# A change to a kernel

A Trainium2 kernel in Tile for eight cores. Each change is traced through the code before it is run; then its result is given, and at the end why.

## The inputs

From the reference program:

~~~python
kernel_name = 'mk_perceiver_d1_seqx_r4_b1bd10'
~~~

The reference program's inputs, by name, type and shape, before any split over the cores:

~~~text
x: bfloat16 [32, 64, 256]
ctx_1024: bfloat16 [32, 1601, 256]
L0_xattn_ws_w: bfloat16 [256, 4096]
L0_xattn_sa_wq: bfloat16 [256, 256]
L0_xattn_sa_wk: bfloat16 [256, 256]
L0_xattn_sa_wv: bfloat16 [256, 256]
L0_xattn_qa_q: bfloat16 [64, 256]
L0_xattn_qa_wk: bfloat16 [256, 256]
L0_xattn_qa_wv: bfloat16 [256, 256]
L0_xattn_mn_w: bfloat16 [64, 256]
L0_xattn_hn_w: bfloat16 [64, 256]
L0_attn_Wq: bfloat16 [256, 256]
L0_attn_bq: bfloat16 [256]
L0_attn_Wk1: bfloat16 [256, 256]
L0_attn_bk1: bfloat16 [256]
L0_attn_Wk2: bfloat16 [256, 256]
L0_attn_bk2: bfloat16 [256]
L0_attn_Wv1: bfloat16 [256, 256]
L0_attn_bv1: bfloat16 [256]
L0_attn_Wv2: bfloat16 [256, 256]
L0_attn_bv2: bfloat16 [256]
L0_attn_g1: bfloat16 [16]
L0_attn_g2: bfloat16 [16]
L0_attn_g3: bfloat16 [16]
L0_attn_g4: bfloat16 [16]
L0_attn_ln_g: bfloat16 [256]
L0_attn_ln_b: bfloat16 [256]
L0_attn_Wo: bfloat16 [256, 256]
L0_attn_bo: bfloat16 [256]
L0_ffn_router_weight: bfloat16 [8, 256]
L0_ffn_router_bias: bfloat16 [8]
L0_ffn_gate_up_proj: bfloat16 [8, 1024, 256]
L0_ffn_gate_up_proj_bias: bfloat16 [8, 1024]
L0_ffn_down_proj: bfloat16 [8, 256, 512]
L0_ffn_down_proj_bias: bfloat16 [8, 256]
~~~

## The kernel

This version passes the check below.

~~~python
import math
from contextlib import ExitStack
import concourse.bass as bass
import concourse.tile as tile
from concourse import mybir
BF = mybir.dt.bfloat16
F32 = mybir.dt.float32
AF = mybir.ActivationFunctionType
OP = mybir.AluOpType
AX = mybir.AxisListType
ALL8 = ("core_a", "core_b", "hbm")
GROUPS = [list(range(8))]
PRE = "L0_attn_"
def input_shard_spec():
    spec = {
        "x": (ALL8, None, None),
        "ctx_1024": (ALL8, None, None),
        "L0_xattn_ws_w": (None, ALL8),
        "L0_ffn_gate_up_proj": (ALL8, None, None),
        "L0_ffn_down_proj": (ALL8, None, None),
    }
    for w in ("Wq", "Wk1", "Wv1", "Wk2", "Wv2", "Wo"):
        spec[PRE + w] = (ALL8, None)
    return spec
class Pinned:
    def __init__(self, tc, eng):
        self.tc, self.eng, self.on = tc, eng, True
    def __getattr__(self, name):
        f = getattr(self.eng, name)
        def call(*a, **k):
            r = f(*a, **k)
            return self.tc.keep_in_program_order(r) if self.on and hasattr(r, "ins") else r
        return call
def kernel(tc, ins, outs):
    nc = tc.nc
    out = outs[0]
    G, SP = nc.gpsimd, nc.sync
    PE, V, A = Pinned(tc, nc.tensor), Pinned(tc, nc.vector), Pinned(tc, nc.scalar)
    GP = Pinned(tc, nc.gpsimd)
    NE = 3072
    O_DN = 2048
    NW = 1024
    NA = 384
    CH = ((0, 104), (104, 97))
    with (
        tc.tile_pool(name="const", bufs=1) as cp,
        tc.tile_pool(name="work", bufs=2) as wp,
        tc.tile_pool(name="ps", bufs=2, space=bass.MemoryType.PSUM) as pm,
        tc.tile_pool(name="chain", bufs=2, space=bass.MemoryType.PSUM) as pc,
        tc.tile_pool(name="pacc", bufs=2, space=bass.MemoryType.PSUM) as pa,
        tc.tile_pool(name="tp", bufs=2, space=bass.MemoryType.PSUM) as pt_,
    ):
        def T(shape, dt, name):
            return cp.tile(shape, dt, name=name)
        ph1 = ExitStack()
        p1 = ph1.enter_context(tc.tile_pool(name="ph1", bufs=1))
        early = ExitStack()
        ep = early.enter_context(tc.tile_pool(name="early", bufs=1))
        def T1(shape, dt, name):
            return p1.tile(shape, dt, name=name)
        def TE(shape, dt, name):
            return ep.tile(shape, dt, name=name)
        def mmps(name):
            return pm.tile([128, 512], F32, name=name, tag="mm")
        def chps(name):
            return pc.tile([128, 512], F32, name=name, tag="ch")
        def chtp(name):
            return pc.tile([128, 1024], BF, name=name, tag="ch")
        def accps(name):
            return pa.tile([128, 512], F32, name=name, tag="acc")
        def tpps(name):
            return pt_.tile([128, 1024], BF, name=name, tag="tp")
        A.preload_act_table_set("exp_and_others")
        ws = TE([128, 2, 512], BF, "ws")
        wkq = TE([128, 2, 256], BF, "wkq")
        wvq = TE([128, 2, 256], BF, "wvq")
        qaq = TE([64, 256], BF, "qaq")
        ctxn0 = T1([104, 4, 2048], BF, "ctxn0")
        ctxn1 = T1([97, 4, 2048], BF, "ctxn1")
        ctx = ins["ctx_1024"]
        def ld_ctx(eng, b):
            eng.dma_start(ctxn0[:, b, :], ctx[b, 0:832, :].rearrange("(n r) d -> n (r d)", r=8))
            eng.dma_start(ctxn1[0:96, b, :], ctx[b, 832:1600, :].rearrange("(n r) d -> n (r d)", r=8))
        wa = TE([128, 256], BF, "wa")
        wb = TE([64, 256], BF, "wb")
        gun = T1([128, 8, 256], BF, "gun")
        dnn = T1([128, 2, 512], BF, "dnn")
        xt = T([128, 2, 256], BF, "xt")
        mnw = T([128, 256], BF, "mnw")
        hnw = T([128, 256], BF, "hnw")
        NB = 1024 + 256 + 8
        brow = T([128, NB], BF, "brow")
        prow = T([128, 128], BF, "prow")
        gcol = T([16, 4], BF, "gcol")
        rwn = T([8, 256], BF, "rwn")
        dbn = T([8, 256], BF, "dbn")
        SP.dma_start(qaq[:], ins["L0_xattn_qa_q"][:, :])
        SP.dma_start(wkq[:], ins["L0_xattn_qa_wk"][:, :].rearrange("(a p) m -> p a m", p=128))
        SP.dma_start(ws[:], ins["L0_xattn_ws_w"][:, :].rearrange("(a p) m -> p a m", p=128))
        ld_ctx(SP, 0)
        SP.dma_start(ctxn1[96:97, :, 0:256], ctx[:, 1600, :].unsqueeze(0))
        ident = T([128, 128], BF, "ident")
        GP.memset(ident[:], 1.0)
        GP.affine_select(out=ident[:], in_=ident[:], compare_op=OP.is_equal, fill=0.0, base=0, pattern=[[-1, 128]], channel_multiplier=1)
        for i, w in enumerate(("Wq", "Wk1", "Wv1", "Wk2")):
            GP.dma_start(wa[32 * i:32 * i + 32, :], ins[PRE + w][:, :])
        for i, w in enumerate(("Wv2", "Wo")):
            GP.dma_start(wb[32 * i:32 * i + 32, :], ins[PRE + w][:, :])
        V.memset(prow[:], 0.0)
        A.dma_start(wvq[:], ins["L0_xattn_qa_wv"][:, :].rearrange("(a p) m -> p a m", p=128))
        for i in range(4):
            SP.dma_start(gcol[:, i:i + 1], ins[PRE + "g%d" % (i + 1)][:].unsqueeze(1))
        A.dma_start(prow[0:64, :], ins["L0_ffn_gate_up_proj_bias"][:, :].rearrange("e (a p) -> (e a) p", p=128))
        for i, w in enumerate(("bq", "ln_g", "ln_b")):
            A.dma_start(prow[64 + 2 * i:66 + 2 * i, :], ins[PRE + w][:].rearrange("(a p) -> a p", p=128))
        A.dma_start(rwn[:], ins["L0_ffn_router_weight"][:, :])
        ld_ctx(SP, 1)
        SP.dma_start(xt[:], ins["x"][:, :, :].rearrange("(t b) n d -> (b n) t d", t=2))
        for h in range(2):
            SP.dma_start(mnw[64 * h:64 * h + 64, :], ins["L0_xattn_mn_w"][:, :])
            SP.dma_start(hnw[64 * h:64 * h + 64, :], ins["L0_xattn_hn_w"][:, :])
        V.memset(brow[:], 0.0)
        for i, w in enumerate(("bk1", "bv1", "bk2", "bv2", "bo")):
            SP.dma_start(brow[0:1, 256 * i:256 * i + 256], ins[PRE + w][:].unsqueeze(0))
        SP.dma_start(brow[0:1, 1280:1288], ins["L0_ffn_router_bias"][:].unsqueeze(0))
        SP.dma_start(dbn[:], ins["L0_ffn_down_proj_bias"][:, :])
        idbig = TE([128, 2, 256], BF, "idbig")
        idl = T([128, 2, 32], BF, "idl")
        CT = T1([128, 16, 4, 202], BF, "CT")
        e0 = T([128, 128], BF, "e0")
        bones = T([128, 128], F32, "bones")
        Pp = [T([128, 202], BF, "Pp%d" % t) for t in range(2)]
        mhalf = T([128, 1], F32, "mhalf")
        V.memset(idbig[:], 0.0)
        for h in range(2):
            GP.tensor_copy(idbig[:, h, 128 * h:128 * h + 128], ident[:])
        pid = nc.scalar.partition_id()
        A.copy(idl[:], idbig[:, :, bass.ds(pid * 32, 32)])
        def early_consts():
            V.memset(CT[:, 2:16, :, 200:201], 0.0)
            V.memset(bones[:], 0.0)
            for h in range(2):
                V.memset(bones[64 * h:64 * h + 64, 64 * h:64 * h + 64], 1.0 / 16384.0)
            for t in range(2):
                V.memset(Pp[t][:], 0.0)
            V.memset(mhalf[:], -0.5)
        evn = [0]
        def evac(dst, src):
            evn[0] += 1
            if evn[0] % 2:
                V.tensor_copy(dst, src)
            else:
                A.copy(dst, src)
        rhsR = TE([128, 2, 320], BF, "rhsR")
        qaqT = TE([128, 2, 64], BF, "qaqT")
        p = tpps("p_q")
        for h in range(2):
            PE.transpose(p[:, 64 * h:64 * h + 64], qaq[:, 128 * h:128 * h + 128], ident[0:64, 0:64])
        V.tensor_copy(qaqT[:], p[:, 0:128].rearrange("p (a b) -> p a b", a=2))
        p = mmps("p_qt")
        for m in range(2):
            for h in range(2):
                PE.matmul(p[:, 64 * m:64 * m + 64], wkq[:, h, 128 * m:128 * m + 128], qaqT[:, h, :], start=(h == 0), stop=(h == 1))
        V.tensor_copy(rhsR[:, :, 256:320], p[:, 0:128].rearrange("p (a b) -> p a b", a=2))
        gs = T1([128, 4, 64], BF, "gs")
        w2s = T1([128, NW], BF, "w2s")
        was = T1([128, NA], BF, "was")
        es = T1([128, NE], BF, "es")
        gall = T1([128, 8, 256], BF, "gall")
        w2all = T1([128, 8, NW], BF, "w2all")
        wat = T([128, 8, NA], BF, "wat")
        wall = T([128, 8, NE], BF, "wall")
        bc = ExitStack()
        cc = bc.enter_context(tc.collective(replica_groups=GROUPS, shared_outs=[gall[:], w2all[:], wat[:], wall[:]], sems=4))
        def bcast(i, dst, src):
            inc = cc.remote_dma_broadcast_einops(dst[:], src, remote_sem=cc.sems[i], repeat="R p f -> S p R f")
            if i < 3:
                tc.keep_in_program_order(cc.last_trigger)
            return lambda: cc.wait_inc(cc.sems[i], inc, acquire=[dst[:]])
        p = mmps("p_g")
        for ft in range(4):
            for m in range(2):
                PE.matmul(p[:, 64 * ft:64 * ft + 64], ws[:, m, 128 * ft:128 * ft + 128], rhsR[:, m, 256:320], start=(m == 0), stop=(m == 1))
        V.tensor_copy(gs[:], p[:, 0:256].rearrange("p (a b) -> p a b", a=4))
        wait_g = bcast(0, gall, gs[:].rearrange("p a b -> p (a b)"))
        ld_ctx(GP, 2)
        ld_ctx(GP, 3)
        E16 = T([16, 256], BF, "E16")
        GP.memset(E16[:], 1.0)
        GP.affine_select(out=E16[:], in_=E16[:], compare_op=OP.is_ge, fill=0.0, base=0, pattern=[[1, 256]], channel_multiplier=-16)
        GP.affine_select(out=E16[:], in_=E16[:], compare_op=OP.is_ge, fill=0.0, base=15, pattern=[[-1, 256]], channel_multiplier=16)
        p = tpps("p_wv")
        for m in range(2):
            for h in range(2):
                PE.transpose(p[:, (2 * m + h) * 128:(2 * m + h + 1) * 128], wvq[:, h, 128 * m:128 * m + 128], ident[:])
        evac(rhsR[:, :, 0:256], p[:, 0:512].rearrange("p (a b) -> p a b", a=2))
        for f2 in range(2):
            p = mmps("p_w2")
            for ft in (2 * f2, 2 * f2 + 1):
                for m in range(2):
                    PE.matmul(p[:, 256 * (ft % 2):256 * (ft % 2) + 256], ws[:, m, 128 * ft:128 * ft + 128], rhsR[:, m, 0:256], start=(m == 0), stop=(m == 1))
            evac(w2s[:, 512 * f2:512 * f2 + 512], p[:])
        wait_w2 = bcast(1, w2all, w2s[:])
        def prep_wa():
            p = tpps("p_wa")
            pv = p[:, 0:384].rearrange("p (c w i) -> p c w i", c=2, w=6)
            for ch in range(2):
                PE.transpose(p[:, 192 * ch:192 * ch + 128], wa[:, 128 * ch:128 * ch + 128], ident[:])
                PE.transpose(p[:, 192 * ch + 128:192 * ch + 192], wb[:, 128 * ch:128 * ch + 128], ident[0:64, 0:64])
            esw = was[:].rearrange("p (c w i) -> p c w i", c=2, w=6)
            V.tensor_tensor(out=esw[:, :, 0:5, :], in0=pv[:, :, 0:5, :], in1=idl[:].unsqueeze(2).to_broadcast([128, 2, 5, 32]), op=OP.add)
            V.tensor_copy(esw[:, :, 5, :], pv[:, :, 5, :])
            return bcast(2, wat, was[:])
        waits = []
        def prep_expert():
            for dh in range(2):
                yield
                p = tpps("p_gu")
                for j in range(8):
                    PE.transpose(p[:, 128 * j:128 * j + 128], gun[:, j, 128 * dh:128 * dh + 128], ident[:])
                evac(es[:, 1024 * dh:1024 * dh + 1024], p[:])
            yield
            p = tpps("p_dn")
            for it in range(4):
                for dt in range(2):
                    PE.transpose(p[:, it * 256 + dt * 128:it * 256 + dt * 128 + 128], dnn[:, dt, 128 * it:128 * it + 128], ident[:])
            evac(es[:, O_DN:O_DN + 1024], p[:])
            waits.append(bcast(3, wall, es[:]))
        def ctx_T(b, ks=(0, 4, 8, 12)):
            for k0 in ks:
                yield
                p = tpps("p_ct")
                pv = p[:, 0:808].rearrange("p (k n) -> p k n", k=4)
                for kk in range(4):
                    k = k0 + kk
                    L = 97 if k < 2 else 96
                    PE.transpose(pv[:, kk, 0:104], ctxn0[:, b, 128 * k:128 * k + 128], ident[0:104, 0:104])
                    PE.transpose(pv[:, kk, 104:104 + L], ctxn1[0:L, b, 128 * k:128 * k + 128], ident[0:L, 0:L])
                if k0 == 0:
                    evac(CT[:, 0:2, b, 0:201], pv[:, 0:2, 0:201])
                    evac(CT[:, 2:4, b, 0:200], pv[:, 2:4, 0:200])
                else:
                    evac(CT[:, k0:k0 + 4, b, 0:200], pv[:, :, 0:200])
        def w2tile(k, ab):
            return 4 * ab + k // 4, k % 4
        PT = [T([104, 2, 2, 2, 64], BF, "PT%d" % t) for t in range(2)]
        def scores(t, sc):
            for k in range(16):
                if k % 4 == 0:
                    yield
                for ab in range(2):
                    R, ft = w2tile(k, ab)
                    for j in range(2):
                        PE.matmul(sc[64 * j:64 * j + 64, 0:200], gall[:, R, ft * 64:ft * 64 + 64],
                                  CT[:, k, 2 * t + j, ab:ab + 200], start=(k == 0 and ab == 0), stop=(k == 15 and ab == 1))
        def softmax(t, sc):
            mx = wp.tile([128, 1], F32, name="mx")
            V.tensor_reduce(out=mx[:], in_=sc[:, 0:200], axis=AX.X, op=OP.max)
            nb = wp.tile([128, 1], F32, name="nb")
            V.tensor_scalar(out=nb[:], in0=mx[:], scalar1=-1.0 / 16, scalar2=None, op0=OP.mult)
            pe = wp.tile([128, 200], F32, name="pe")
            sm = wp.tile([128, 1], F32, name="sm")
            A.activation(pe[:], sc[:, 0:200], AF.Exp, bias=nb[:], scale=1.0 / 16, accum_out=sm[:])
            V.reciprocal(sm[:], sm[:])
            V.tensor_scalar(out=Pp[t][:, 1:201], in0=pe[:], scalar1=sm[:], scalar2=None, op0=OP.mult)
        def probs_T(t):
            p = tpps("p_pt")
            for c, (m0, L) in enumerate(CH):
                for ab in range(2):
                    PE.transpose(p[0:L, (2 * c + ab) * 128:(2 * c + ab + 1) * 128], Pp[t][:, m0 + 1 - ab:m0 + 1 - ab + L], ident[:])
            for c, (m0, L) in enumerate(CH):
                for j in range(2):
                    evac(PT[t][0:L, c, j, :, :], p[0:L, 256 * c:256 * c + 256].rearrange("p (a j q) -> p j a q", a=2, j=2)[:, j])
        xln = T([128, 2, 256], F32, "xln")
        def rsig(dst, src, eps):
            l = wp.tile([128, 1], F32, name="lnt")
            V.tensor_scalar(out=l[:], in0=src, scalar1=eps, scalar2=None, op0=OP.add)
            G.tensor_tensor(out=dst, in0=l[:], in1=mhalf[:], op=OP.pow)
        def lnorm(dst, src):
            st = wp.tile([128, 6], F32, name="st")
            V.bn_stats(out=st[:], in_=src)
            mv = wp.tile([128, 2], F32, name="mv")
            V.bn_aggr(out=mv[:], in_=st[:])
            rs = wp.tile([128, 1], F32, name="rs")
            rsig(rs[:], mv[:, 1:2], 1e-05)
            V.tensor_scalar(out=dst, in0=src, scalar1=mv[:, 0:1], scalar2=rs[:], op0=OP.subtract, op1=OP.mult)
        x1 = T([128, 2, 256], F32, "x1")
        def memory(t, mem):
            PWT = pwp.tile([128, 16, 2, 2, 64], BF, name="PWT")
            for k0 in range(0, 16, 2):
                p = mmps("pw") if t == 0 or k0 % 4 == 0 else pt_.tile([128, 512], F32, name="pw2", tag="tp")
                for kk in range(2):
                    k = k0 + kk
                    for j in range(2):
                        b = 2 * t + j
                        for c, (m0, L) in enumerate(CH):
                            if c == 1 and k >= 2:
                                L = 96
                            src = ctxn0 if c == 0 else ctxn1
                            o = (2 * kk + j) * 128
                            PE.matmul(p[:, o:o + 128], src[0:L, b, 128 * k:128 * k + 128],
                                      PT[t][0:L, c, j, :, :].rearrange("p a q -> p (a q)"), start=(c == 0), stop=(c == 1))
                pv = p[:].rearrange("p (k j a q) -> p k a j q", k=2, j=2, a=2)
                yield
                for kk in range(2):
                    evac(PWT[:, k0 + kk], pv[:, kk])
                for kk in range(2):
                    k = k0 + kk
                    for ab in range(2):
                        R, ft = w2tile(k, ab)
                        PE.matmul(mem[:, 0:256], PWT[:, k, ab].rearrange("p j q -> p (j q)"),
                                  w2all[:, R, ft * 256:ft * 256 + 256], start=(k == 0 and ab == 0), stop=(k == 15 and ab == 1))
        def rms_rstd(mem, col, ss):
            PE.matmul(mem[:, col:col + 1], bones[:], ss, start=True, stop=True)
            r = wp.tile([128, 1], F32, name="rr")
            rsig(r[:], mem[:, col:col + 1], 1.1920929e-07)
            return r
        def post_mem(t, mem):
            junk = wp.tile([128, 256], BF, name="junk")
            ss = wp.tile([128, 1], F32, name="ss")
            A.activation(junk[:], mem[:, 0:256], AF.Square, accum_out=ss[:])
            r = rms_rstd(mem, 256, ss[:])
            yield
            h = wp.tile([128, 256], F32, name="h")
            V.scalar_tensor_tensor(out=h[:], in0=mem[:, 0:256], scalar=r[:], in1=mnw[:], op0=OP.mult, op1=OP.mult)
            V.tensor_tensor(out=h[:], in0=h[:], in1=xln[:, t, :], op=OP.add)
            junk = wp.tile([128, 256], BF, name="junk")
            ss = wp.tile([128, 1], F32, name="ss2")
            A.activation(junk[:], h[:], AF.Square, accum_out=ss[:])
            yield
            hw = wp.tile([128, 256], F32, name="hw", bufs=1)
            V.tensor_tensor(out=hw[:], in0=h[:], in1=hnw[:], op=OP.mult)
            r = rms_rstd(mem, 257, ss[:])
            yield
            V.scalar_tensor_tensor(out=x1[:, t, :], in0=hw[:], scalar=r[:], in1=xt[:, t, :], op0=OP.mult, op1=OP.add)
        pcols = T([128, 70], F32, "pcols")
        bu1 = T([128, 32], F32, "bu1")
        bg1 = T([128, 32], F32, "bg1")
        gE = T([16, 2, 256], BF, "gE")
        gcf = T([16, 4], F32, "gcf")
        o16 = T([16, 128], BF, "o16")
        g13 = T([128, 512], BF, "g13")
        bo1 = T([128, 128], BF, "bo1")
        gp = T([128, 2, 4], F32, "gp")
        bqg = T([128, 2], F32, "bqg")
        mask4 = T([128, 512], BF, "mask4")
        rwT = T([128, 2, 8], BF, "rwT")
        def consts_g2():
            GP.memset(e0[:], 0.0)
            GP.memset(e0[0:1, :], 1.0)
            GP.memset(bo1[:], 0.0)
            for h in range(2):
                GP.memset(bo1[64 * h:64 * h + 64, 64 * h:64 * h + 64], 1.0)
        def consts_v():
            V.memset(o16[:], 1.0 / 64)
            V.tensor_copy(gcf[:], gcol[:])
            for i in range(2):
                V.tensor_scalar(out=gE[:, i, :], in0=E16[:], scalar1=gcf[:, 2 * i:2 * i + 1], scalar2=None, op0=OP.mult)
        def consts_p():
            p = tpps("p_pr")
            PE.transpose(p[:, 0:128], prow[:], ident[:])
            for dh in range(2):
                PE.transpose(p[:, 128 + 8 * dh:136 + 8 * dh], rwn[:, 128 * dh:128 * dh + 128], ident[0:8, 0:8])
            p2 = chps("p_og")
            for i in range(2):
                PE.matmul(p2[:, 256 * i:256 * i + 256], o16[:], gE[:, i, :], start=True, stop=True)
            p3 = chps("p_gp")
            for ch in range(2):
                PE.matmul(p3[:, 4 * ch:4 * ch + 4], E16[:, 128 * ch:128 * ch + 128], gcol[:], start=True, stop=True)
            PE.matmul(p3[:, 128:256], E16[:, 0:128], E16[:, 0:128], start=True, stop=True)
            V.tensor_copy(pcols[:], p[:, 0:70])
            V.tensor_copy(rwT[:], p[:, 128:144].rearrange("p (a b) -> p a b", a=2))
            return p2, p3
        def consts_e(p2, p3):
            V.tensor_scalar(out=bu1[:], in0=pcols[:, 0:64].rearrange("p (e u i) -> p e u i", e=8, u=2)[:, :, 1, :],
                            scalar1=1.0, scalar2=None, op0=OP.add)
            V.tensor_scalar(out=bg1[:], in0=pcols[:, 0:64].rearrange("p (e u i) -> p e u i", e=8, u=2)[:, :, 0, :],
                            scalar1=1.702, scalar2=None, op0=OP.mult)
            V.tensor_copy(g13[:], p2[:])
            V.tensor_copy(gp[:], p3[:, 0:8].rearrange("p (a b) -> p a b", a=2))
            for ch in range(2):
                V.tensor_scalar(out=bqg[:, ch:ch + 1], in0=pcols[:, 64 + ch:65 + ch], scalar1=gp[:, ch, 3:4], scalar2=gp[:, ch, 1:2], op0=OP.mult, op1=OP.add)
            for i in range(4):
                V.tensor_scalar(out=mask4[:, 128 * i:128 * i + 128], in0=p3[:, 128:256], scalar1=1.0 / 64, scalar2=None, op0=OP.mult)
        def W(w, ch):
            o = ch * 192 + w * 32
            return wat[:, :, o:o + 32]
        wqT = T([128, 2, 256], BF, "wqT")
        def mk_wq():
            for ch in range(2):
                G.tensor_copy(wqT[:, ch, :].rearrange("p (r i) -> p r i", r=8), W(0, ch))
        x2 = T([128, 2, 256], F32, "x2")
        hnT = T([128, 2, 256], BF, "hnT")
        acc = T([128, 2, 256], F32, "acc")
        cw = T([128, 2, 8], F32, "cw")
        def to_T(src, name, sc=None):
            p = chtp("p_t")
            for ch in range(2):
                PE.transpose(p[:, 128 * ch:128 * ch + 128], src[:, 128 * ch:128 * ch + 128], ident[:])
            return p
        def attn(t):
            xn = wp.tile([128, 256], BF, name="xn")
            yield
            lnorm(xn[:], x1[:, t, :])
            yield
            p = to_T(xn, "p_xn")
            yield
            xnT = wp.tile([128, 2, 128], BF, name="xnT")
            evac(xnT[:], p[:, 0:256].rearrange("p (a b) -> p a b", a=2))
            yield
            kv = wp.tile([128, 4, 256], BF, name="kv")
            for half in range(2):
                p = chps("p_kv")
                PE.matmul(p[:], e0[:], brow[:, 512 * half:512 * half + 512], start=True, stop=False)
                for ch in range(2):
                    o = ch * 192 + (1 + 2 * half) * 32
                    PE.matmul(p[:].rearrange("p (w r i) -> p r w i", w=2, r=8), xnT[:, ch, :],
                              wat[:, :, o:o + 64].rearrange("p r (w i) -> p r w i", w=2), start=False, stop=(ch == 1))
                yield
                ev = V.tensor_copy if half == 0 else A.copy
                ev(kv[:, 2 * half:2 * half + 2, :], p[:].rearrange("p (a b) -> p a b", a=2))
            yield
            sms, p12s = [], []
            for j in range(2):
                p = chps("p_s")
                r = slice(64 * j, 64 * j + 64)
                for i in range(2):
                    for ch in range(2):
                        c = slice(128 * ch, 128 * ch + 128)
                        PE.matmul(p[:, 256 * i + 128 * ch:256 * i + 128 * ch + 128], kv[r, 2 * i, c], kv[r, 2 * i + 1, c], start=True, stop=True)
                yield
                sm = wp.tile([128, 512], BF, name="smk")
                V.tensor_tensor(out=sm[:], in0=p[:], in1=mask4[:], op=OP.mult)
                p12 = wp.tile([128, 256], BF, name="p12")
                G.tensor_tensor(out=p12[:], in0=sm[:, 0:256], in1=sm[:, 256:512], op=OP.mult)
                sms.append(sm)
                p12s.append(p12)
            yield
            qT = wp.tile([128, 2, 128], BF, name="qT")
            qg = wp.tile([128, 2, 128], BF, name="qg")
            p = chps("p_qT")
            for oh in range(2):
                for ch in range(2):
                    PE.matmul(p[:, 128 * oh:128 * oh + 128], wqT[:, ch, 128 * oh:128 * oh + 128], xnT[:, ch, :], start=(ch == 0), stop=(ch == 1))
            for oh in range(2):
                A.activation(qT[:, oh, :], p[:, 128 * oh:128 * oh + 128], AF.Identity, bias=pcols[:, 64 + oh:65 + oh])
            for oh in range(2):
                A.activation(qg[:, oh, :], p[:, 128 * oh:128 * oh + 128], AF.Identity, bias=bqg[:, oh:oh + 1], scale=gp[:, oh, 3:4])
            yield
            p = chps("p_uv")
            for i in range(2):
                PE.matmul(p[:, 256 * i:256 * i + 256], bo1[:], kv[:, 3 - 2 * i, :], start=True, stop=True)
            uv = wp.tile([128, 512], BF, name="uvk")
            V.tensor_tensor(out=uv[:], in0=p[:], in1=g13[:], op=OP.mult)
            yield
            p = chps("p_o")
            for ch in range(2):
                for j in range(2):
                    q = slice(64 * j, 64 * j + 64)
                    PE.matmul(p[q, :].rearrange("p (i c e) -> p i c e", i=2, c=2)[:, :, ch, :], qT[:, ch, q],
                              sms[j][:].rearrange("p (i c e) -> p i c e", i=2, c=2)[:, :, ch, :], start=True, stop=True)
            yield
            y = wp.tile([128, 512], BF, name="abk")
            V.tensor_tensor(out=y[:], in0=p[:], in1=uv[:], op=OP.mult)
            y13 = wp.tile([128, 256], BF, name="y13")
            V.tensor_tensor(out=y13[:], in0=y[:, 0:256], in1=y[:, 256:512], op=OP.add)
            yield
            p = chps("p_o4")
            for ch in range(2):
                c = slice(128 * ch, 128 * ch + 128)
                for j in range(2):
                    q = slice(64 * j, 64 * j + 64)
                    PE.matmul(p[q, c], qg[:, ch, q], p12s[j][:, c], start=True, stop=True)
            ao = wp.tile([128, 256], F32, name="ao")
            V.tensor_tensor(out=ao[:], in0=p[:, 0:256], in1=y13[:], op=OP.add)
            n = wp.tile([128, 256], BF, name="xn")
            yield
            lnorm(n[:], ao[:])
            yield
            p = to_T(n, "p_n")
            nT = wp.tile([128, 2, 128], BF, name="xnT")
            V.tensor_scalar(out=nT[:, 0, :], in0=p[:, 0:128], scalar1=pcols[:, 66:67], scalar2=pcols[:, 68:69], op0=OP.mult, op1=OP.add)
            A.activation(nT[:, 1, :], p[:, 128:256], AF.Identity, bias=pcols[:, 69:70], scale=pcols[:, 67:68])
            p = chps("p_o2")
            PE.matmul(p[:, 0:256], e0[:], brow[:, 1024:1280], start=True, stop=False)
            for ch in range(2):
                PE.matmul(p[:, 0:256], nT[:, ch, :], W(5, ch), start=False, stop=(ch == 1))
            yield
            V.tensor_tensor(out=x2[:, t, :], in0=p[:, 0:256], in1=x1[:, t, :], op=OP.add)
            hn = wp.tile([128, 256], BF, name="xn")
            yield
            lnorm(hn[:], x2[:, t, :])
            yield
            p = to_T(hn, "p_hn")
            yield
            evac(hnT[:, :, 128 * t:128 * t + 128], p[:, 0:256].rearrange("p (a b) -> p a b", a=2))
        def router(t):
            yield
            p = chps("p_r")
            PE.matmul(p[:, 0:8], e0[:], brow[:, 1280:1288], start=True, stop=False)
            for dh in range(2):
                PE.matmul(p[:, 0:8], hnT[:, dh, 128 * t:128 * t + 128], rwT[:, dh, :], start=False, stop=(dh == 1))
            yield
            lg = wp.tile([128, 8], F32, name="lg")
            V.tensor_copy(lg[:], p[:, 0:8])
            m8 = wp.tile([128, 8], F32, name="m8")
            V.max(out=m8[:], in_=lg[:])
            nm = wp.tile([128, 1], F32, name="nm")
            V.tensor_scalar(out=nm[:], in0=m8[:, 0:1], scalar1=-0.5, scalar2=None, op0=OP.mult)
            ex = wp.tile([128, 8], F32, name="ex")
            yield
            th = wp.tile([128, 8], F32, name="th")
            A.activation(th[:], lg[:], AF.Tanh, bias=nm[:], scale=0.5)
            V.tensor_scalar(out=ex[:], in0=th[:], scalar1=-1.0, scalar2=1.0, op0=OP.mult, op1=OP.add)
            yield
            V.reciprocal(ex[:], ex[:])
            V.scalar_tensor_tensor(out=ex[:], in0=th[:], scalar=1.0, in1=ex[:], op0=OP.add, op1=OP.mult)
            yield
            su = wp.tile([128, 1], F32, name="su")
            V.scalar_tensor_tensor(out=ex[:], in0=lg[:], scalar=m8[:, 3:4], in1=ex[:], op0=OP.is_ge, op1=OP.mult, accum_out=su[:])
            V.reciprocal(su[:], su[:])
            cb = wp.tile([128, 8], BF, name="cb")
            V.tensor_scalar(out=cb[:], in0=ex[:], scalar1=su[:], scalar2=None, op0=OP.mult)
            V.tensor_scalar(out=cw[:, t, :], in0=ex[:], scalar1=su[:], scalar2=1.0 / 1.702, op0=OP.mult, op1=OP.mult)
            yield
            p = chtp("p_c")
            PE.transpose(p[0:8, 0:128], cb[:], ident[:])
            cT = wp.tile([8, 128], BF, name="cT")
            V.tensor_copy(cT[:], p[0:8, 0:128])
            yield
            p = chps("p_db")
            PE.matmul(p[:, 0:256], cT[:], dbn[:], start=True, stop=True)
            yield
            V.tensor_tensor(out=acc[:, t, :], in0=p[:, 0:256], in1=x2[:, t, :], op=OP.add)
        yo = T([128, 512], BF, "yo")
        SMAX = 1.702 * 7.0 / (1.0 + math.exp(-1.702 * 7.0))
        def ffn_up(e, t, hs):
            s = fp.tile([128, 512], BF, name="fs")
            u = fp.tile([128, 512], BF, name="fu")
            for g in range(2):
                yield
                p = mmps("p_gt") if g == 0 else pt_.tile([128, 512], F32, name="p_up", tag="tp")
                for it in range(4):
                    for dh in range(2):
                        o = dh * 1024 + g * 512 + it * 128
                        PE.matmul(p[:, 128 * it:128 * it + 128], wall[:, e, o:o + 128], hnT[:, dh, 128 * t:128 * t + 128], start=(dh == 0), stop=(dh == 1))
                if g == 0:
                    for it in range(4):
                        c = 4 * e + it
                        f = slice(128 * it, 128 * it + 128)
                        A.activation(s[:, f], p[:, f], AF.Silu, bias=bg1[:, c:c + 1], scale=1.702)
                else:
                    V.tensor_tensor(out=u[:].rearrange("p (a b) -> p a b", a=4), in0=p[:].rearrange("p (a b) -> p a b", a=4),
                                    in1=bu1[:, 4 * e:4 * e + 4].unsqueeze(2).to_broadcast([128, 4, 128]), op=OP.add)
            V.tensor_scalar(out=u[:], in0=u[:], scalar1=8.0, scalar2=-6.0, op0=OP.min, op1=OP.max)
            V.tensor_scalar(out=s[:], in0=s[:], scalar1=SMAX, scalar2=None, op0=OP.min)
            h = fp.tile([128, 512], BF, name="fh")
            G.tensor_tensor(out=h[:], in0=s[:], in1=u[:], op=OP.mult)
            hs.append((e, t, h))
        def ffn_down(e, t, s):
            p = accps("p_dnp")
            for it in range(4):
                PE.matmul(p[:, 0:256], s[:, 128 * it:128 * it + 128], wall[:, e, O_DN + 256 * it:O_DN + 256 * it + 256],
                          start=(it == 0), stop=(it == 3))
            dst = yo[:, 256 * t:256 * t + 256] if e == 7 else acc[:, t, :]
            V.scalar_tensor_tensor(out=dst, in0=p[:, 0:256], scalar=cw[:, t, e:e + 1], in1=acc[:, t, :], op0=OP.mult, op1=OP.add)
        wait_wa = prep_wa()
        GP.dma_start(gun[:], ins["L0_ffn_gate_up_proj"][0].rearrange("(a p) m -> p a m", p=128))
        GP.dma_start(dnn[:], ins["L0_ffn_down_proj"][0].rearrange("(a p) m -> p a m", p=128))
        def run(*gens):
            for g in gens:
                if g is not None:
                    for _ in g:
                        pass
        def seq(*gens):
            for g in gens:
                if g is not None:
                    yield
                    yield from g
        def weave(main, fill, n, m):
            while True:
                for _ in range(n):
                    if next(main, END) is END:
                        return
                for _ in range(m):
                    next(fill, END)
        END = object()
        def as_gen(f, *a):
            f(*a)
            return
            yield
        run(ctx_T(0))
        early_consts()
        consts_g2()
        consts_v()
        cst = consts_p()
        run(ctx_T(1))
        wait_g()
        sc0 = accps("sc")
        run(scores(0, sc0))
        consts_e(*cst)
        softmax(0, sc0)
        run(ctx_T(2, (0, 4)))
        probs_T(0)
        lnorm(xln[:, 0, :], xt[:, 0, :])
        lnorm(xln[:, 1, :], xt[:, 1, :])
        wait_w2()
        PE.on = V.on = A.on = False
        early.close()
        pwp = ph1.enter_context(tc.tile_pool(name="pwp", bufs=1, reuse_waits="tile"))
        mem0 = accps("mem")
        sc1 = accps("sc")
        fill = seq(ctx_T(2, (8, 12)), prep_expert(), ctx_T(3), scores(1, sc1), as_gen(softmax, 1, sc1), as_gen(probs_T, 1))
        weave(memory(0, mem0), fill, 1, 1)
        wait_wa()
        mk_wq()
        chain0 = seq(post_mem(0, mem0), attn(0), router(0))
        weave(fill, chain0, 1, 1)
        mem1 = accps("mem")
        weave(memory(1, mem1), chain0, 1, 2)
        run(chain0)
        ph1.close()
        ph2 = ExitStack()
        fp = ph2.enter_context(tc.tile_pool(name="ffn", bufs=4, reuse_waits="tile"))
        waits[0]()
        bc.close()
        yall = [fp.tile([128, 8, 256], BF, name="yall%d" % t, bufs=1) for t in range(2)]
        ov = out[:, :, :].rearrange("(r t b) n d -> (b n) r t d", r=8, t=2)
        with tc.collective(replica_groups=GROUPS, shared_outs=[y[:] for y in yall], sems=2) as cc:
            def send(t):
                inc = cc.remote_dma_broadcast_einops(yall[t][:], yo[:, 256 * t:256 * t + 256], remote_sem=cc.sems[t], repeat="R p f -> S p R f")
                cc.wait_inc(cc.sems[t], inc, acquire=[yall[t][:]])
                SP.dma_start(ov[:, :, t], yall[t][:])
            def ffn(t):
                prev = []
                for e in range(8):
                    yield from ffn_up(e, t, prev)
                    if len(prev) > 2:
                        yield
                        ffn_down(*prev.pop(0))
                for q in prev:
                    yield
                    ffn_down(*q)
            chain1 = seq(post_mem(1, mem1), attn(1), router(1))
            ffn0 = ffn(0)
            weave(chain1, ffn0, 2, 1)
            run(ffn0)
            send(0)
            run(ffn(1))
            send(1)
        ph2.close()
~~~

## The check

Each version is built for the chip and then run in the instruction-level simulator with its race detector on. The run must end, and the outputs must be finite and agree with the reference within bounds. A version can fail by a data race, a semaphore race, a deadlock, NaN or inf, wrong values, a read of memory that it has not written, or a refusal by the build. The simulator fills memory that was never written with NaN and refuses most reads of bytes that still belong to an earlier tile. Tile gives a tile its slot at its first write; tiles of one tag take their slots in the order in which the code first writes them, while other ready work may be reordered; a deadlock over slots is found when the kernel is built.

## Change 1, to the kernel above

~~~diff
--- before.py
+++ after.py
@@ -71,6 +71,15 @@
         def tpps(name):
             return pt_.tile([128, 1024], BF, name=name, tag="tp")
         A.preload_act_table_set("exp_and_others")
+        wz = cp.tile([128, 512], BF, name="wz")
+        V.memset(wz[:], 0.0)
+        wps = [None]
+        def warm(n):
+            if wps[0] is None:
+                wps[0] = chps("warm")
+            for _ in range(n):
+                PE.matmul(wps[0][:], wz[:, 0:128], wz[:], start=True, stop=True)
+        warm(4)
         ws = TE([128, 2, 512], BF, "ws")
         wkq = TE([128, 2, 256], BF, "wkq")
         wvq = TE([128, 2, 256], BF, "wvq")
@@ -157,6 +166,7 @@
         for h in range(2):
             PE.transpose(p[:, 64 * h:64 * h + 64], qaq[:, 128 * h:128 * h + 128], ident[0:64, 0:64])
         V.tensor_copy(qaqT[:], p[:, 0:128].rearrange("p (a b) -> p a b", a=2))
+        warm(2)
         p = mmps("p_qt")
         for m in range(2):
             for h in range(2):
@@ -177,6 +187,7 @@
             if i < 3:
                 tc.keep_in_program_order(cc.last_trigger)
             return lambda: cc.wait_inc(cc.sems[i], inc, acquire=[dst[:]])
+        warm(2)
         p = mmps("p_g")
         for ft in range(4):
             for m in range(2):
@@ -194,6 +205,7 @@
             for h in range(2):
                 PE.transpose(p[:, (2 * m + h) * 128:(2 * m + h + 1) * 128], wvq[:, h, 128 * m:128 * m + 128], ident[:])
         evac(rhsR[:, :, 0:256], p[:, 0:512].rearrange("p (a b) -> p a b", a=2))
+        warm(2)
         for f2 in range(2):
             p = mmps("p_w2")
             for ft in (2 * f2, 2 * f2 + 1):
@@ -303,7 +315,10 @@
                 pv = p[:].rearrange("p (k j a q) -> p k a j q", k=2, j=2, a=2)
                 yield
                 for kk in range(2):
-                    evac(PWT[:, k0 + kk], pv[:, kk])
+                    if kk == 1 or (t == 1 and k0 % 4 == 2):
+                        A.copy(PWT[:, k0 + kk], pv[:, kk])
+                    else:
+                        V.tensor_copy(PWT[:, k0 + kk], pv[:, kk])
                 for kk in range(2):
                     k = k0 + kk
                     for ab in range(2):
@@ -417,8 +432,8 @@
                     PE.matmul(p[:].rearrange("p (w r i) -> p r w i", w=2, r=8), xnT[:, ch, :],
                               wat[:, :, o:o + 64].rearrange("p r (w i) -> p r w i", w=2), start=False, stop=(ch == 1))
                 yield
-                ev = V.tensor_copy if half == 0 else A.copy
-                ev(kv[:, 2 * half:2 * half + 2, :], p[:].rearrange("p (a b) -> p a b", a=2))
+                V.tensor_copy(kv[:, 2 * half, :], p[:, 0:256])
+                A.copy(kv[:, 2 * half + 1, :], p[:, 256:512])
             yield
             sms, p12s = [], []
             for j in range(2):
@@ -549,13 +564,19 @@
                         c = 4 * e + it
                         f = slice(128 * it, 128 * it + 128)
                         A.activation(s[:, f], p[:, f], AF.Silu, bias=bg1[:, c:c + 1], scale=1.702)
+                elif t == 0 and e % 2 == 0:
+                    for it in range(4):
+                        c = 4 * e + it
+                        f = slice(128 * it, 128 * it + 128)
+                        A.activation(u[:, f], p[:, f], AF.Identity, bias=bu1[:, c:c + 1])
                 else:
                     V.tensor_tensor(out=u[:].rearrange("p (a b) -> p a b", a=4), in0=p[:].rearrange("p (a b) -> p a b", a=4),
                                     in1=bu1[:, 4 * e:4 * e + 4].unsqueeze(2).to_broadcast([128, 4, 128]), op=OP.add)
             V.tensor_scalar(out=u[:], in0=u[:], scalar1=8.0, scalar2=-6.0, op0=OP.min, op1=OP.max)
             V.tensor_scalar(out=s[:], in0=s[:], scalar1=SMAX, scalar2=None, op0=OP.min)
             h = fp.tile([128, 512], BF, name="fh")
-            G.tensor_tensor(out=h[:], in0=s[:], in1=u[:], op=OP.mult)
+            for f in (slice(0, 256), slice(256, 512)):
+                G.tensor_tensor(out=h[:, f], in0=s[:, f], in1=u[:, f], op=OP.mult)
             hs.append((e, t, h))
         def ffn_down(e, t, s):
             p = accps("p_dnp")
@@ -589,12 +610,16 @@
             f(*a)
             return
             yield
+        warm(2)
         run(ctx_T(0))
         early_consts()
+        warm(3)
         consts_g2()
         consts_v()
         cst = consts_p()
+        warm(2)
         run(ctx_T(1))
+        wps[0] = None
         wait_g()
         sc0 = accps("sc")
         run(scores(0, sc0))
~~~

### Trace

1. The diff, hunk by hunk.
   - Hunk 1 adds `wz` (const pool, [128,512] BF, 1024 bytes per partition), a zero memset, and `warm(n)`. That function takes one `chps("warm")` tile (pool `chain`, tag `ch`, one 2 KiB bank), keeps it in `wps[0]`, and issues n matmuls. `warm(4)` follows.
   - Hunks 2 to 4 add `warm(2)` before `p_qt`, before `p_g`, and before the `p_w2` loop.
   - Hunk 5 chooses the engine for each `PWT` evacuation by `kk`, `t` and `k0`.
   - Hunk 6 splits each `kv` evacuation into a Vector half and a Scalar half of one `p_kv` bank.
   - Hunk 7 writes `u` through `A.activation(... AF.Identity, bias=bu1 ...)` for t = 0 and even e, and splits the `fh` product in two halves.
   - Hunk 8 adds `warm(2)`, `warm(3)`, `warm(2)` around `ctx_T(0)`, `early_consts` and `consts_p`, then `wps[0] = None` after `run(ctx_T(1))`.

2. Are the bytes and shapes of `warm` legal? `V.memset(wz[:], 0.0)` writes all of `wz` before the first read, and the dependency on it is tracked. The stationary operand is `wz[:, 0:128]`, the moving one 512 columns, the output 512 fp32, which is 2048 bytes: one bank, the most that the Trainium skill's PSUM page allows one matmul. `start=True, stop=True` each time overwrites. Zero times zero is finite, and nothing reads the result.

3. Does the extra 1024 bytes fit? The sum per partition, small tiles at 32 bytes:
   - const: inputs and rows 5936; `ident` to `mhalf` 2016; `wat` 6144 and `wall` 49152; `E16`, `PT`, `xln`, `x1` 6656; `pcols` to `rwT` 4256; `wqT` to `yo` 7232. Total 81392.
   - ph1: 16384 + 16384 + 4096 + 2048 + 25856 + 512 + 2048 + 768 + 6144 + 4096 + 16384 = 94720.
   - work: 11808 twice, plus `hw` 1024, plus 17 small tags at 64, gives 25728.
   - early is 2048+1024+1024+512+512+512+1024+1280+256 = 8192, and `PWT` in `pwp` is 16·2·2·64·2 = 8192; they are not open together.

   The sum is 210032, and 211056 with `wz`. The limit is about 208 KiB, so roughly 1.8 KB remains. It fits on this count.

4. Tag `ch` has `bufs=2`. Who asks for its slots, in order? First trip: `warm(4)` writes `warm`, slot 0. The `p_q`, `p_ct`, `p_wv` and `p_wa` tiles use tag `tp`; `p_qt`, `p_g`, `p_w2` use `mm`. So through `warm(3)` only `warm` is live on `ch`, and nothing competes.

5. Middle: `consts_p` runs `p2 = chps("p_og")` and writes it with `o16`/`gE`, which takes slot 1. Then `p3 = chps("p_gp")` is written by `PE.matmul(p3[:, 4 * ch:4 * ch + 4], E16[...], gcol[:], ...)`. That first write needs a third slot, or a release of one of the two.

6. Can `warm` have been released by then? A tile's release depends on all its accessors. The line after `cst = consts_p()` is the new `warm(2)`, and `wps[0]` is still the same tile, because `wps[0] = None` comes only after `run(ctx_T(1))`. So slot 0 is freed only when those two last matmuls finish.

7. Could those two matmuls be scheduled ahead of `p_gp`? `PE` is `Pinned` with `on` True, and `call` passes each instruction to `tc.keep_in_program_order`. `PE.on = V.on = A.on = False` is executed only after `wait_w2()`. All matmuls here are therefore held in written order on the TensorEngine: `p_gp` first, `warm(2)` after. The release of slot 0 waits on an instruction that must follow the one waiting for the slot.

8. Could slot 1 be released instead? The reader of `p_og` is `V.tensor_copy(g13[:], p2[:])` in `consts_e`, called after `run(scores(0, sc0))`. Vector is pinned as well. Ahead of that copy on Vector stand some of the `evac` copies of `run(ctx_T(1))`: `evn` alternates, so successive evacuations give Vector a share. They read `p_ct` tiles that the TensorEngine transposes only after `p_gp`, in pinned order. Also ahead are `V.tensor_copy(pcols[:], ...)` and the `bu1`/`bg1` operations. So slot 1 also waits on TensorEngine work behind `p_gp`. Neither slot can come free: a closed cycle.

9. Was this also so before the change? There `p_og` and `p_gp` were the only two `ch` tiles up to `consts_e`, exactly two slots, and each was released by it; `to_T` and `attn` ask only later. The third, long-lived tile is what is new.

10. Remaining hunks. Hunk 5: with t = 0, k0 = 0, kk 0 goes to Vector and kk 1 to Scalar; with t = 1, k0 = 2 both go to Scalar; each still writes the whole `PWT[:, k]`. Both engines read one bank, a pair the PSUM page counts as a collision, but Tile serializes two engines on one bank within a tensor.

11. Hunk 6: half 0 writes `kv[:, 0]` and `kv[:, 1]`, half 1 writes `kv[:, 2]` and `kv[:, 3]`, from columns 0:256 and 256:512, the same bytes as before. The bank sharing is ordered as in step 10.

12. Hunk 7: for e = 0, it = 3 the bias is `bu1[:, 3:4]` and the slice 384:512; for e = 6, it = 3 it is column 27 of 32. Identity with a [128,1] bias adds the same value that the `tensor_tensor` broadcast adds. The two halves 0:256 and 256:512 cover `fh`, SBUF only, legal for GPSIMD. Values are unchanged.

13. Weighing: the operands and values of the other hunks hold, and space closes with little to spare. The `ch` cycle does not depend on timing: `p_gp` needs a slot, slot 0 needs the later pinned `warm(2)`, and slot 1 needs pinned Vector work fed by later TensorEngine work. A deadlock over slots is found when the kernel is built, before any run. The forecast is a deadlock.

Verdict before the run: it deadlocks (chance of passing: 3 in 100).

### Result

The version deadlocked.

~~~text
concourse.bass_interp.DeadlockException: Deadlock detected!
Tile p_gp_367 (needed by I-368, InstMatmult from kernel.py::31) is waiting for a slot of tag 'ch' of pool 'chain' (bufs=2); all of that tag's slots are held by p_og_364, warm_121.
If the tiles on a line above must be live at the same time, raise bufs= for their tag or give some of them another tag.
Core 0, ins I-369, InstMatmult from kernel.py::31 deadlocked waiting for instruction I-368, InstMatmult from kernel.py::31 to start in instruction I-369
Core 0, ins I-370, InstMatmult from kernel.py::31 deadlocked waiting for instruction I-368, InstMatmult from kernel.py::31 to start in instruction I-370
~~~

## Trying a fix

Step 6 with steps 7 and 8 found it: p_gp_367 waits at I-368 while warm_121 and p_og_364 fill both slots of 'ch'. The long-lived warm tile needs a bank outside that tag; 'acc' is unused until sc0, after the last warm matmul.

~~~diff
--- before.py
+++ after.py
@@ -77,5 +77,5 @@
         def warm(n):
             if wps[0] is None:
-                wps[0] = chps("warm")
+                wps[0] = accps("warm")
             for _ in range(n):
                 PE.matmul(wps[0][:], wz[:, 0:128], wz[:], start=True, stop=True)
~~~

With warm in 'acc', p_og and p_gp own both slots of 'ch', as in the passing kernel. In 'acc', sc0 takes the second slot; mem0 can take warm's, whose last matmul is pinned before scores. At most two tiles are needed at once, and no PSUM is added. The remaining risk is SBUF, by the trace's count 211056 of about 212,800 bytes, or a hidden fault in the engine splits. Both look unlikely. Chance of passing: 91 in 100.

The patched version passed the check.

The pass confirms that `warm` was the tile too many for `ch` and that `acc` has room for it; it was not run on a chip. The patch cures the fault, adds no order, keeps all `warm` calls and gives up no overlap, since `acc` is otherwise idle until `sc0`. The engine splits passed together, none proven alone. "211056" repeats the trace's sum; with `brow` padded it is 211072.

## Why change 1 failed

The deciding rule comes from the code and the message: a slot is free only after its tile's last access, and pinned order puts that access after the request for the slot. The passing kernel writes the same two tiles in `consts_p`, but there they alone use the two slots of their tag, and both are released before `to_T` and `attn` ask for more.

On a chip. The build stops while the instructions are being ordered, so no program exists and nothing reaches a chip.

The trace in hindsight. The forecast was right, by the right cause. Steps 5 to 8 decided it, and they hold.

Step 3 is slightly off: "inputs and rows 5936" leaves `brow` at 2576 bytes, while the padding to 32 gives 2592, so that line is 5952. The sums become 210048 and 211072 with `wz`, and roughly 1.8 KB remains of about 208 KiB; the conclusion stands.

The trace named no second fault, and the patched version shows none under the check. The evacuation, `kv` and `ffn_up` edits of steps 10 to 12 are unchanged in the patched version, which passes.

To carry over. When a new tile is kept across program text and reused later, count the live tiles of its tag at every first write between its first and last use. Where instructions are pinned, check whether its last access comes after a request that needs its slot.
